# A change to a kernel

A Trainium2 kernel in Tile for eight cores. Each change is traced through the code before it is run; then its result is given, and at the end why.

## The inputs

From the reference program:

~~~python
kernel_name = 'mk_flamingo_gated_d1_seqx_r8_996d9e'
~~~

The reference program's inputs, by name, type and shape, before any split over the cores:

~~~text
x: bfloat16 [64, 128, 128]
ctx_768: bfloat16 [64, 120, 96]
g_xattn: bfloat16 [1]
g_ffn: bfloat16 [1]
L0_xattn_Wq: bfloat16 [128, 128]
L0_xattn_bq: bfloat16 [128]
L0_xattn_Wk: bfloat16 [96, 128]
L0_xattn_bk: bfloat16 [128]
L0_xattn_Wv: bfloat16 [96, 128]
L0_xattn_bv: bfloat16 [128]
L0_xattn_Wo: bfloat16 [128, 128]
L0_xattn_bo: bfloat16 [128]
L0_ffn_n1_w: bfloat16 [128]
L0_ffn_n2_w: bfloat16 [128]
L0_ffn_wq: bfloat16 [128, 128]
L0_ffn_wk: bfloat16 [128, 128]
L0_ffn_wv: bfloat16 [128, 128]
L0_ffn_wo: bfloat16 [128, 128]
L0_ffn_qn_w: bfloat16 [8]
L0_ffn_kn_w: bfloat16 [8]
L0_ffn_gate_w: bfloat16 [4, 128]
L0_ffn_e0_up: bfloat16 [256, 128]
L0_ffn_e0_down: bfloat16 [128, 256]
L0_ffn_e1_w1: bfloat16 [256, 128]
L0_ffn_e1_w2: bfloat16 [256, 128]
L0_ffn_e1_down: bfloat16 [128, 256]
L0_ffn_e2_l1: bfloat16 [256, 128]
L0_ffn_e2_l2: bfloat16 [256, 256]
L0_ffn_e2_l3: bfloat16 [256, 256]
L0_ffn_e2_l4: bfloat16 [128, 256]
L0_ffn_e3_down: bfloat16 [128, 128]
L0_ffn_e3_up: bfloat16 [256, 128]
L0_ffn_e3_out: bfloat16 [128, 256]
~~~

## The kernel

This version passes the check below.

~~~python
import numpy as np
import ml_dtypes
import concourse.tile as tile
from concourse import bass, mybir
AF = mybir.ActivationFunctionType
ALU = mybir.AluOpType
AX = mybir.AxisListType
BF = mybir.dt.bfloat16
F32 = mybir.dt.float32
FH = mybir.dt.float16
CORES = ("core_a", "core_b", "hbm")
NB = 8
GB = 2
NG = NB // GB
T = 128
C = 128
SK = 120
CC = 96
H = 16
HD = 8
SCALE = HD ** -0.5
LN_EPS = 1e-5
RMS_EPS = 1.1920929e-07
BIG = 1e30
HUGE = 3.3895313892515355e38
def input_shard_spec():
    return {"x": (CORES, None, None), "ctx_768": (CORES, None, None)}
def const_tables():
    p = np.arange(128)
    eye = np.eye(128)
    e16 = (p[:, None] // 8 == np.arange(16)[None, :]).astype(np.float64)
    selw = np.zeros((128, 240))
    selw[:, 112:128] = e16
    selT = np.zeros((128, 8, 128))
    for b in range(8):
        selT[16 * b + p // 8, b, p] = 1.0
    cm = np.zeros((128, 4, 64))
    q = np.arange(64)
    cm[0:64] = (p[0:64, None] <= q[None, :])[:, None]
    on1 = np.zeros((128, 56))
    on1[:, 24:32] = 1.0
    on2 = np.zeros((128, 48))
    on2[0:64, 16:24] = 1.0
    on2[64:128, 24:32] = 1.0
    bf = lambda a: a.reshape(128, -1).astype(ml_dtypes.bfloat16)
    mask = (((p // 8) % 4)[:, None] == np.arange(4)[None, :]).astype(np.float32)
    rep = np.zeros((128, 128))
    rep[p % 8, p] = 1.0
    return {
        "f32": np.concatenate([mask, np.full((128, 4), -0.5, np.float32), np.full((128, 16), -1.0, np.float32)], axis=1),
        "fp16": eye.astype(np.float16),
        "eye": np.concatenate([bf(eye), bf(on1)], axis=1),
        "late": np.concatenate([bf(selw), bf(cm), bf(rep), bf(on2)], axis=1),
        "selT": bf(selT),
    }
def kernel(tc, ins, outs):
    nc = tc.nc
    out = outs[0]
    W = {k[3:]: v for k, v in ins.items() if k.startswith("L0_")}
    with (
        tc.sbuf_pool(name="const", bufs=1) as cst,
        tc.sbuf_pool(name="work", bufs=4) as wk,
        tc.sbuf_pool(name="prob", bufs=6) as pp,
        tc.psum_pool(name="pv", bufs=1) as ppv,
        tc.psum_pool(name="mm", bufs=3) as pmm,
    ):
        tab = {k: (nc.inline_tensor(v, name="tab_" + k), v.shape) for k, v in const_tables().items()}
        xs = cst.tile([T, NB, C], BF, name="xs")
        ys = cst.tile([SK, NB, CC], BF, name="ys")
        def load(eng, name, src, shape, dt):
            t = cst.tile(shape, dt, name=name)
            eng.dma_start(out=t[:], in_=src)
            return t
        def ctab(eng, k, dt):
            return load(eng, "k_" + k, tab[k][0][:, :], list(tab[k][1]), dt)
        def xload(g, eng):
            s = slice(g * GB, (g + 1) * GB)
            eng.dma_start(out=xs[:, s, :], in_=ins["x"][s].rearrange("b t c -> t b c"))
        def yload(g, eng):
            s = slice(g * GB, (g + 1) * GB)
            eng.dma_start(out=ys[:, s, :], in_=ins["ctx_768"][s].rearrange("b t c -> t b c"))
        def col(name, n=128, eng=None):
            return load(eng or nc.sync, "c_" + name, W[name][:].unsqueeze(1), [n, 1], BF)
        sy, po = nc.sync, nc.gpsimd
        def part(t, src, eng, a, b):
            eng.dma_start(out=t[:, a:b, :], in_=src[a:b].rearrange("b t c -> t b c"))
        x_in, y_in = ins["x"], ins["ctx_768"]
        part(xs, x_in, sy, 0, 2)
        part(ys, y_in, nc.scalar, 0, 2)
        eye = ctab(sy, "eye", BF)
        ident, on1 = eye[:, 0:128], eye[:, 128:184]
        kf = ctab(nc.scalar, "f32", F32)
        mask, pw4, pw1 = kf[:, 0:4], kf[:, 4:8], kf[:, 8:24]
        wx = {}
        for n, r, e in (("Wk", CC, sy), ("Wv", CC, po), ("Wq", C, po)):
            wx[n] = load(e, "x" + n, W["xattn_" + n][:, :], [r, 128], BF)
        identh = ctab(sy, "fp16", FH)
        bk_b = col("xattn_bk")
        bq_b = col("xattn_bq")
        nc.scalar.preload_act_table_set("natural_log_exp_and_others")
        part(xs, x_in, sy, 2, 8)
        part(ys, y_in, sy, 2, 8)
        gts = cst.tile([128, 2], BF, name="gts")
        po.dma_start(out=gts[:, 0:1], in_=ins["g_xattn"][:].partition_broadcast(128))
        po.dma_start(out=gts[:, 1:2], in_=ins["g_ffn"][:].partition_broadcast(128))
        wx["Wo"] = load(sy, "xWo", W["xattn_Wo"][:, :], [C, 128], BF)
        bv_b = col("xattn_bv")
        bo_r = load(sy, "bo_r", W["xattn_bo"][:].unsqueeze(0), [1, 128], BF)
        wn = {}
        def wload(n, rows, cols, eng):
            blk = max(1, rows // 128)
            p = min(rows, 128)
            wn[n] = load(eng, "n_" + n, W["ffn_" + n].rearrange("(k p) c -> p k c", p=p), [p, blk, cols], BF)
        n1_b = col("ffn_n1_w")
        for n in ("wq", "wk", "wv", "wo"):
            wload(n, 128, 128, sy)
        late = ctab(sy, "late", BF)
        selw, cmask, rep, on2 = late[:, 0:240], late[:, 240:496], late[:, 496:624], late[:, 624:672]
        qkn = cst.tile([8, 2], BF, name="qkn")
        for j, n in enumerate(("ffn_qn_w", "ffn_kn_w")):
            sy.dma_start(out=qkn[:, j:j + 1], in_=W[n][:].unsqueeze(1))
        selT_t = ctab(sy, "selT", BF)
        selT = selT_t[:].rearrange("p (b a) -> p b a", b=8)
        n2row = load(sy, "n2row", W["ffn_n2_w"][:].partition_broadcast(128), [128, 128], BF)
        wload("gate_w", 4, 128, sy)
        for n in ("e2_l1", "e3_up", "e0_up", "e1_w1", "e1_w2"):
            wload(n, 256, 128, sy)
        wload("e2_l2", 256, 256, sy)
        wload("e2_l3", 256, 256, sy)
        wload("e3_down", 128, 128, sy)
        for n in ("e0_down", "e1_down", "e2_l4", "e3_out"):
            wload(n, 128, 256, sy)
        warm = cst.tile([128, 512], BF, name="warm")
        nc.vector.memset(warm[:], 0.0)
        ones1 = cst.tile([1, 128], BF, name="ones1")
        nc.vector.memset(ones1[:], 1.0)
        pv2 = ppv.tile([128, 2, 2, T], F32, name="pv")
        def heat(n):
            for _ in range(n):
                nc.tensor.matmul(pv2[:], lhsT=warm[:, 0:128], rhs=warm[:], start=True, stop=True)
        cb = cst.tile([128, 4], F32, name="cb")
        for i, v in enumerate((LN_EPS, 0.0, RMS_EPS)):
            nc.vector.memset(cb[:, i:i + 1], v)
        vx = cst.tile([SK, 24 + NB * H * 32], FH, name="vx")
        vs = cst.tile([128, 24 + NB * H * 32], FH, name="vs")
        vz = cst.tile([128, 16 + NB * 8 * 32], FH, name="vz")
        def zero(t, margin, n, G):
            a = 0 if G == 0 else margin + G * GB * n * 32
            b = margin + (G + 1) * GB * n * 32
            nc.gpsimd.memset(t[:, a:b].bitcast(F32), 0.0)
        def blocks(t, margin, G, n, off, parts=slice(0, 128)):
            a = margin + G * GB * n * 32
            return t[parts, a:a + GB * n * 32].rearrange("p (n e) -> p n e", e=32)[:, :, off:off + 8]
        zero(vx, 24, H, 0)
        def fcol(src, name, parts=128):
            t = cst.tile([parts, 1], F32, name=name)
            nc.gpsimd.tensor_copy(t[:], src)
            return t
        bkc, bqc = fcol(bk_b[:], "bkc"), fcol(bq_b[:], "bqc")
        n1c = fcol(n1_b[:], "n1c")
        for G in range(1, NG):
            zero(vx, 24, H, G)
        for G in range(NG):
            zero(vs, 24, H, G)
            zero(vz, 16, 8, G)
        tg = cst.tile([128, 2], F32, name="tg")
        wT = {}
        wo_s = wx["Wo"]
        brow = cst.tile([1, 2, 128], BF, name="brow")
        wqk = cst.tile([128, 1], F32, name="wqk")
        yT = cst.tile([CC, NB, SK], BF, name="yT")
        kTx = cst.tile([128, NB, SK], FH, name="kTx")
        x1 = cst.tile([T, NB, C], F32, name="x1")
        mvx = cst.tile([T, NB, 2], F32, name="mvx")
        rsx = cst.tile([T, NB], F32, name="rsx")
        def grp(G):
            return slice(G * GB, (G + 1) * GB)
        def trans(dst, src, kparts):
            idn = identh if src.dtype == FH else ident
            nc.tensor.transpose(dst, src, idn[0:kparts, 0:kparts])
        def heads8(ap):
            return ap.rearrange("p b (h d) -> p (b h) d", d=8)
        def bn(dst, src):
            st = wk.tile([T, 6], F32, name="st")
            nc.vector.bn_stats(st[:], src)
            nc.vector.bn_aggr(dst, st[:])
        def rsqrt_act(dst, src, bias, scale=1.0):
            nc.scalar.activation(dst, src, AF.Ln, scale=scale, bias=cb[:, bias:bias + 1])
            nc.scalar.activation(dst, dst, AF.Exp, scale=-0.5)
        def masked(src):
            dst = wk.tile([128, GB, 4, T], FH, name="qbd")
            for j in range(4):
                nc.vector.tensor_scalar(dst[:, :, j, :], src, mask[:, j:j + 1], None, op0=ALU.mult)
            return dst
        qx, aTx, sop, aTs, mop = {}, {}, {}, {}, {}
        def x_stats(bs):
            for b in bs:
                bn(mvx[:, b, :], xs[:, b, :])
            yield
            rsqrt_act(rsx[:, bs[0]:bs[-1] + 1], mvx[:, bs[0]:bs[-1] + 1, 1], 0)
            yield
        def cross_pre(G):
            gs, bs = grp(G), range(G * GB, (G + 1) * GB)
            ps = pmm.tile([128, GB, 128], BF, name="mm")
            for i, b in enumerate(bs):
                trans(ps[0:CC, i, 0:SK], ys[:, b, :], SK)
            if G == 0:
                for _ in x_stats([0, 1]):
                    pass
            yield
            nc.vector.tensor_copy(yT[:, gs, :], ps[0:CC, :, 0:SK])
            xn = wk.tile([T, GB, C], FH, name="xn")
            for i, b in enumerate(bs):
                nc.vector.tensor_scalar(xn[:, i, :], xs[:, b, :], mvx[:, b, 0:1], rsx[:, b:b + 1],
                                        op0=ALU.subtract, op1=ALU.mult)
            yield
            ps = pmm.tile([128, GB, 128], FH, name="mm")
            for i in range(GB):
                trans(ps[:, i, :], xn[:, i, :], 128)
            kv = pmm.tile([128, 512], F32, name="mm")
            nc.tensor.matmul(kv[:, 0:GB * SK], lhsT=wx["Wk"][:], rhs=yT[:, gs, :], start=True, stop=True)
            yield
            xnT = wk.tile([C, GB, T], FH, name="xnT")
            nc.vector.tensor_copy(xnT[:], ps[:])
            nc.scalar.activation(kTx[:, gs, :], kv[:, 0:GB * SK].rearrange("p (b k) -> p b k", b=GB),
                                 AF.Identity, bias=bkc[:])
            yield
            ps = pmm.tile([128, GB, 128], F32, name="mm")
            nc.tensor.matmul(ps[:], lhsT=wx["Wq"][:], rhs=xnT[:], start=True, stop=True)
            for i, b in enumerate(bs):
                nc.tensor.matmul(kv[0:SK, 256 + 128 * i:384 + 128 * i], lhsT=yT[:, b, :], rhs=wx["Wv"][:],
                                 start=True, stop=True)
            yield
            qT = wk.tile([128, GB, T], FH, name="qT")
            nc.scalar.activation(qT[:], ps[:], AF.Identity, bias=bqc[:])
            yield
            qx[G] = masked(qT[:])
            nc.vector.tensor_copy(blocks(vx, 24, G, H, 0, slice(0, SK)),
                                  kv[0:SK, 256:512].rearrange("p (h d) -> p h d", d=8))
        def cross_S(G, i, half, s):
            for gi in range(2):
                g = 2 * half + gi
                r = slice(32 * g, 32 * g + 32)
                nc.tensor.matmul(s[0:SK, gi, :], lhsT=kTx[r, G * GB + i, :], rhs=qx[G][r, i, :, :],
                                 start=True, stop=True, tile_position=(32 * g, 0))
        def cross_PV(G, i, pv, sm, P):
            for dst, ones in ((pv, False), (sm, True)):
                for j in range(4):
                    for g in range(4):
                        p = 24 + ((G * GB + i) * H + 4 * g + j) * 32 - 8 * j
                        lhsT = on1[0:SK, 24 - 8 * j:56 - 8 * j] if ones else vx[0:SK, p:p + 32]
                        nc.tensor.matmul(dst[32 * g:32 * g + 32, :], lhsT=lhsT,
                                         rhs=P[g // 2][0:SK, g % 2, j * 128:(j + 1) * 128],
                                         start=(j == 0), stop=(j == 3), tile_position=(0, 32 * g),
                                         skip_group_check=True)
        def self_S(G, i, half, s):
            qbd, kn = sop[G][0:2]
            mm = nc.tensor.matmul
            for gi in range(2):
                g = 2 * half + gi
                r = slice(32 * g, 32 * g + 32)
                mm(s[:, gi, 0:256], lhsT=kn[r, i, :], rhs=qbd[r, i, :, 64:128], start=True, stop=True,
                   tile_position=(32 * g, 0), skip_group_check=True)
            for t in range(2):
                for gi in range(2):
                    g = 2 * half + gi
                    r = slice(32 * g, 32 * g + 32)
                    mm(s[64 * t:64 * t + 64, gi, 256:384], lhsT=kn[r, i, 0:64], rhs=qbd[r, i, t::2, 0:64],
                       start=True, stop=True, tile_position=(32 * g, 64 * t), skip_group_check=True)
        def self_mask(p):
            hi = p[64:128, :, 0:384].rearrange("p g (a q) -> p g a q", q=64)
            nc.gpsimd.affine_select(hi, hi, pattern=[[0, 2], [0, 6], [1, 64]], base=0, channel_multiplier=-1,
                                    compare_op=ALU.is_ge, fill=0.0)
            lo = p[0:64, :, 256:384]
            nc.vector.tensor_tensor(lo, lo, cmask[0:64].rearrange("p (g q) -> p g q", g=2), op=ALU.mult)
        def self_PV(G, i, pv, sm, P):
            b = G * GB + i
            mm = nc.tensor.matmul
            for dst, ones in ((pv, False), (sm, True)):
                for j in range(4):
                    for g in range(4):
                        p = 24 + (b * H + 4 * g + j) * 32 - 8 * j
                        lhsT = on1[:, 24 - 8 * j:56 - 8 * j] if ones else vs[:, p:p + 32]
                        mm(dst[32 * g:32 * g + 32, 64:128], lhsT=lhsT,
                           rhs=P[g // 2][:, g % 2, j * 64:(j + 1) * 64],
                           start=(j == 0), stop=(j == 3), tile_position=(0, 32 * g), skip_group_check=True)
                for c in range(2):
                    for g in range(4):
                        p = 16 + (b * 8 + 2 * g + c) * 32 - 16 * c
                        lhsT = on2[:, 16 - 16 * c:48 - 16 * c] if ones else vz[:, p:p + 32]
                        mm(dst[32 * g:32 * g + 32, 0:64], lhsT=lhsT,
                           rhs=P[g // 2][:, g % 2, 256 + 64 * c:320 + 64 * c],
                           start=(c == 0), stop=(c == 1), tile_position=(0, 32 * g), skip_group_check=True)
        def norm(slot, dst, scale=None):
            rec = wk.tile([128, T], F32, name="rec")
            nc.scalar.activation(rec[:], pv2[:, slot, 1], AF.Ln)
            nc.scalar.activation(rec[:], rec[:], AF.Exp, scale=-1.0)
            yield
            if scale is not None:
                nc.vector.scalar_tensor_tensor(dst, pv2[:, slot, 0], scale, rec[:], op0=ALU.mult, op1=ALU.mult)
            else:
                nc.vector.tensor_tensor(dst, pv2[:, slot, 0], rec[:], op=ALU.mult)
        def wtrans(n, scale=None, zero=False, dt=BF):
            src = wn[n]
            p, blk, cols = src.shape[0], src.shape[1], src.shape[2]
            kb = cols // 128
            t = cst.tile([128, kb, blk * p], dt, name="t_" + n)
            if zero:
                nc.gpsimd.memset(t[:, :, 0:32], 0.0)
            ps = pmm.tile([128, kb, blk * p], BF, name="mm")
            for k in range(kb):
                for b in range(blk):
                    trans(ps[:, k, b * p:(b + 1) * p], src[:, b, k * 128:(k + 1) * 128], p)
            yield
            if scale is not None:
                nc.vector.tensor_scalar(t[:], ps[:], scale, None, op0=ALU.mult)
            elif zero:
                nc.vector.tensor_copy(t[:, :, 32:], ps[:, :, 32:])
            else:
                nc.vector.tensor_copy(t[:], ps[:])
            wT[n] = t
            yield
        def consts():
            tge = cst.tile([128, 2], F32, name="tge")
            nc.scalar.activation(tge[:], gts[:], AF.Exp, scale=2.0)
            yield
            nc.vector.tensor_scalar(tge[:], tge[:], 1.0, None, op0=ALU.add)
            nc.vector.reciprocal(tg[:], tge[:])
            nc.vector.tensor_scalar(tg[:], tg[:], -2.0, 1.0, op0=ALU.mult, op1=ALU.add)
            ps = pmm.tile([128, 512], F32, name="mm")
            nc.tensor.matmul(ps[0:1, 0:128], lhsT=bv_b[:], rhs=wo_s[:], start=True, stop=True)
            yield
            bsum = cst.tile([1, 128], F32, name="bsum")
            nc.vector.tensor_tensor(bsum[:], bo_r[:], ps[0:1, 0:128], op=ALU.add)
            nc.vector.tensor_scalar(bsum[:], bsum[:], tg[0:1, 0:1], None, op0=ALU.mult)
            nc.vector.tensor_copy(brow[:, 0], bsum[:])
            nc.vector.tensor_tensor(brow[:, 1], bsum[:], brow[:, 0], op=ALU.subtract)
            yield
            for n in ("wq", "wk", "wv"):
                yield from wtrans(n, scale=n1c[:], dt=FH)
            yield from wtrans("wo", zero=True)
            ps = pmm.tile([128, 512], F32, name="mm")
            nc.tensor.matmul(ps[:, 0:2], lhsT=rep[0:8, :], rhs=qkn[:], start=True, stop=True)
            yield
            qkw = cst.tile([128, 2], F32, name="qkw")
            nc.vector.tensor_copy(qkw[:], ps[:, 0:2])
            nc.vector.tensor_tensor(wqk[:], qkw[:, 0:1], qkw[:, 1:2], op=ALU.mult)
        def moe_weights():
            for n in ("gate_w", "e2_l1", "e3_down", "e0_up", "e1_w1", "e2_l2", "e3_up", "e1_w2", "e2_l3"):
                yield from wtrans(n)
            for n in ("e0_down", "e1_down", "e3_out", "e2_l4"):
                yield from wtrans(n, zero=True)
        def chain_a(G):
            gs, bs = grp(G), range(G * GB, (G + 1) * GB)
            aT = aTx[G]
            ps = pmm.tile([T, GB, C], F32, name="mm")
            nc.tensor.matmul(ps[:], lhsT=ident, rhs=xs[:, gs, :], start=True, stop=False)
            for k in range(2):
                nc.tensor.matmul(ps[:], lhsT=ones1[:], rhs=brow[:, k].unsqueeze(1).to_broadcast([1, GB, 128]),
                                 start=False, stop=False)
            for i in range(GB):
                nc.tensor.matmul(ps[:, i, :], lhsT=aT[:, i, :], rhs=wo_s[:], start=False, stop=(i == GB - 1))
            yield
            nc.scalar.copy(x1[:, gs, :], ps[:])
            yield
            mv = wk.tile([T, GB, 2], F32, name="mv")
            for i, b in enumerate(bs):
                bn(mv[:, i, :], x1[:, b, :])
            rv = wk.tile([T, 2, GB], F32, name="rv")
            nc.vector.tensor_scalar(rv[:, 0], mv[:, :, 1], LN_EPS, None, op0=ALU.add)
            nc.vector.tensor_scalar(rv[:, 1], mv[:, :, 1], 1.0 + RMS_EPS, RMS_EPS * LN_EPS,
                                    op0=ALU.mult, op1=ALU.add)
            yield
            rsqrt_act(rv[:], rv[:], 1)
            yield
            hh = wk.tile([T, GB, C], FH, name="hh")
            for i, b in enumerate(bs):
                nc.vector.tensor_scalar(hh[:, i, :], x1[:, b, :], mv[:, i, 0:1], rv[:, 1, i:i + 1],
                                        op0=ALU.subtract, op1=ALU.mult)
            z = wk.tile([T, GB, C], F32, name="z")
            for i, b in enumerate(bs):
                nc.gpsimd.tensor_scalar(z[:, i, :], x1[:, b, :], mv[:, i, 0:1], rv[:, 0, i:i + 1],
                                        op0=ALU.subtract, op1=ALU.mult)
            yield
            ps = pmm.tile([128, GB, 128], FH, name="mm")
            for i in range(GB):
                trans(ps[:, i, :], hh[:, i, :], 128)
            yield
            hT = wk.tile([C, GB, T], FH, name="hT")
            nc.vector.tensor_copy(hT[:], ps[:])
            yield
            ps = pmm.tile([128, 2, GB, T], F32, name="mm")
            for a, n in enumerate(("wq", "wk")):
                nc.tensor.matmul(ps[:, a], lhsT=wT[n][:, 0, :], rhs=hT[:], start=True, stop=True)
            yield
            raw = wk.tile([128, 2, GB, T], FH, name="raw")
            nc.scalar.copy(raw[:], ps[:])
            ps = pmm.tile([128, 2, GB, 128], F32, name="mm")
            for i in range(GB):
                nc.tensor.matmul(ps[:, 0, i, :], lhsT=hT[:, i, :], rhs=wT["wv"][:, 0, :], start=True, stop=True)
            for i in range(GB):
                nc.tensor.matmul(ps[64:128, 1, i, :], lhsT=hT[:, i, 0:64], rhs=wT["wv"][:, 0, :],
                                 start=True, stop=True, tile_position=(0, 64))
            yield
            sq = wk.tile([128, 2, GB, T], FH, name="sq")
            nc.vector.tensor_tensor(sq[:], raw[:], raw[:], op=ALU.mult)
            nc.vector.tensor_copy(blocks(vs, 24, G, H, 0), heads8(ps[:, 0]))
            nc.gpsimd.tensor_copy(
                blocks(vz, 16, G, 8, 0, slice(0, 64)),
                blocks(vs, 24, G, H, 0, slice(0, 64)).rearrange("p (c t) d -> p c t d", t=2)[:, :, 0, :])
            nc.vector.tensor_copy(
                blocks(vz, 16, G, 8, 8, slice(64, 128)),
                ps[64:128, 1].rearrange("p b (c t d) -> p (b c) t d", t=2, d=8)[:, :, 1, :])
            yield
            ps = pmm.tile([128, T], F32, name="mm")
            n = 2 * GB
            for k in range(n):
                nc.tensor.matmul(ps[:], lhsT=selw[:, 112 - 16 * k:240 - 16 * k], rhs=sq[:, k // GB, k % GB, :],
                                 start=(k == 0), stop=(k == n - 1))
            yield
            rs = wk.tile([128, T], F32, name="rs")
            nc.scalar.activation(rs[:], ps[:], AF.Ln, scale=1.0 / HD, bias=cb[:, 2:3])
            rsb = wk.tile([128, T], FH, name="rsb")
            nc.scalar.activation(rsb[:], rs[:], AF.Exp, scale=-0.5)
            yield
            ps = pmm.tile([128, 2, GB, T], F32, name="mm")
            for k in range(n):
                nc.tensor.matmul(ps[:, k // GB, k % GB, :], lhsT=selT[:, k, :], rhs=rsb[:], start=True, stop=True)
            yield
            qn = wk.tile([128, GB, T], FH, name="qT")
            nc.vector.tensor_tensor(qn[:], raw[:, 0], ps[:, 0], op=ALU.mult)
            kn = wk.tile([128, GB, T], FH, name="kn")
            nc.vector.scalar_tensor_tensor(kn[:], raw[:, 1], wqk[:, 0:1], ps[:, 1], op0=ALU.mult, op1=ALU.mult)
            yield
            sop[G] = (masked(qn[:]), kn, z)
        def chain_b(G):
            gs, z, aT = grp(G), sop[G][2], aTs[G]
            ps = pmm.tile([T, GB, C], F32, name="mm")
            for i in range(GB):
                nc.tensor.matmul(ps[:, i, :], lhsT=aT[:, i, :], rhs=wT["wo"][:, 0, :], start=True, stop=True)
            yield
            x2 = wk.tile([T, GB, C], F32, name="x2")
            nc.vector.tensor_tensor(x2[:], z[:], ps[:], op=ALU.add)
            mv = wk.tile([T, GB, 2], F32, name="mv2")
            for i in range(GB):
                bn(mv[:, i, :], x2[:, i, :])
            ms = wk.tile([T, GB], F32, name="ms")
            nc.vector.tensor_tensor(ms[:], mv[:, :, 0], mv[:, :, 0], op=ALU.mult)
            nc.vector.tensor_tensor(ms[:], ms[:], mv[:, :, 1], op=ALU.add)
            yield
            r3 = wk.tile([T, GB], F32, name="r3")
            if G < NG - 1:
                rsqrt_act(r3[:], ms[:], 2)
            else:
                nc.gpsimd.tensor_scalar(r3[:], ms[:], RMS_EPS, None, op0=ALU.add)
                nc.gpsimd.tensor_tensor(r3[:], r3[:], pw4[:, 0:GB], op=ALU.pow)
            yield
            xf = wk.tile([T, GB, C], FH, name="xf")
            for i in range(GB):
                nc.vector.scalar_tensor_tensor(xf[:, i, :], x2[:, i, :], r3[:, i:i + 1], n2row[:],
                                               op0=ALU.mult, op1=ALU.mult)
            base = wk.tile([T, GB, C], F32, name="base")
            nc.gpsimd.tensor_scalar(base[:], x2[:], tg[:, 1:2], None, op0=ALU.mult)
            nc.gpsimd.tensor_tensor(base[:], base[:], x1[:, gs, :], op=ALU.add)
            yield
            ps = pmm.tile([128, GB, 128], FH, name="mm")
            for i in range(GB):
                trans(ps[:, i, :], xf[:, i, :], 128)
            yield
            xfT = wk.tile([C, GB, T], FH, name="xfT")
            nc.vector.tensor_copy(xfT[:], ps[:])
            mop[G] = [xfT, base]
            yield
            if G % 2:
                yield from gates(G // 2)
        gw = {}
        def gates(Q):
            gp, n4 = nc.vector, 2 * GB
            ps = pmm.tile([T, n4, 4], F32, name="mm")
            for i in range(n4):
                nc.tensor.matmul(ps[:, i, :], lhsT=mop[2 * Q + i // GB][0][:, i % GB, :],
                                 rhs=wT["gate_w"][:, 0, :], start=True, stop=True)
            yield
            t4 = lambda nm: wk.tile([T, n4, 4], F32, name=nm)
            bc4 = lambda a: a.unsqueeze(2).to_broadcast([T, n4, 4])
            lg = t4("lg")
            gp.tensor_scalar(lg[:], ps[:], -HUGE, HUGE, op0=ALU.max, op1=ALU.min)
            mx = wk.tile([T, n4], F32, name="mx")
            gp.tensor_reduce(mx[:], lg[:], axis=AX.X, op=ALU.max)
            d = t4("gd")
            gp.tensor_tensor(d[:], lg[:], bc4(mx[:]), op=ALU.subtract)
            yield
            e = t4("ge")
            if Q == 0:
                nc.scalar.activation(e[:], d[:], AF.Exp)
            else:
                th = t4("gth")
                nc.scalar.activation(th[:], d[:], AF.Tanh, scale=0.5)
            rk = t4("grk")
            gp.memset(rk[:], 0.0)
            for s in range(1, 4):
                n = 4 - s
                ge = t4("gge")
                gp.tensor_tensor(ge[:, :, 0:n], lg[:, :, 0:n], lg[:, :, s:4], op=ALU.is_ge)
                gp.tensor_tensor(rk[:, :, s:4], rk[:, :, s:4], ge[:, :, 0:n], op=ALU.add)
                gp.scalar_tensor_tensor(rk[:, :, 0:n], rk[:, :, 0:n], 1.0, ge[:, :, 0:n],
                                        op0=ALU.add, op1=ALU.subtract)
            yield
            if Q == 1:
                den = t4("gden")
                gp.tensor_scalar(den[:], th[:], -1.0, 1.0, op0=ALU.mult, op1=ALU.add)
                gp.reciprocal(den[:], den[:])
                gp.scalar_tensor_tensor(e[:], th[:], 1.0, den[:], op0=ALU.add, op1=ALU.mult)
            sel = t4("gsel")
            gp.scalar_tensor_tensor(sel[:], rk[:], 1.5, e[:], op0=ALU.is_lt, op1=ALU.mult)
            den2 = t4("gden2")
            gp.scalar_tensor_tensor(den2[:], e[:], 1e-8, sel[:], op0=ALU.mult, op1=ALU.add)
            sm = wk.tile([T, n4], F32, name="gsm")
            gp.tensor_reduce(sm[:], den2[:], axis=AX.X, op=ALU.add)
            gp.reciprocal(sm[:], sm[:])
            gp.tensor_scalar(sm[:], sm[:], tg[:, 1:2], None, op0=ALU.mult)
            w = t4("gw")
            gp.tensor_tensor(w[:], sel[:], bc4(sm[:]), op=ALU.mult)
            gw[Q] = w
        active = []
        class Job:
            def __init__(self, gen, then=None):
                self.gen, self.then, self.done = gen, then, False
            def step(self):
                if self.done:
                    return False
                try:
                    next(self.gen)
                except StopIteration:
                    self.done = True
                    if self.then:
                        self.then()
                return True
            def finish(self):
                n = 0
                while self.step():
                    n += 1
                if n:
                    print("FORCED", n, self.gen.__name__)
        def start(gen, then=None):
            j = Job(gen, then)
            active.append(j)
            return j
        def advance():
            for j in list(active):
                j.step()
                if j.done:
                    active.remove(j)
        pre, ca = {}, {}
        units = [(k, G, i, h) for k in "cs" for G in range(NG) for i in range(GB) for h in range(2)]
        nu = len(units)
        s_t, p_t, pv_t = {}, {}, {}
        def emit_S(u):
            k, G, i, h = units[u]
            (pre if k == "c" else ca)[G].finish()
            s_t[u] = psc.tile([128, 2, 512], F32, name="sc")
            (cross_S if k == "c" else self_S)(G, i, h, s_t[u])
        def emit_exp(u):
            k, G, i, h = units[u]
            p = pp.tile([128, 2, 512], BF, name="p")
            parts, width = (SK, 512) if k == "c" else (128, 384)
            nc.scalar.activation(p[0:parts, :, 0:width], s_t.pop(u)[0:parts, :, 0:width], AF.Exp, scale=SCALE)
            if k == "s":
                self_mask(p)
            p_t[u] = p
        def emit_PV(u):
            k, G, i, h = units[u]
            (cross_PV if k == "c" else self_PV)(G, i, pv2[:, i, 0], pv2[:, i, 1], [p_t.pop(u - 1), p_t.pop(u)])
            if i == 0:
                (aTx if k == "c" else aTs)[G] = wk.tile([C, GB, T], FH, name="aT" + k)
            dst = (aTx if k == "c" else aTs)[G][:, i, :]
            def then():
                if k == "c":
                    ca[G] = start(chain_a(G))
                else:
                    start(chain_b(G))
            start(norm(i, dst, tg[:, 0:1] if k == "c" else None), then if i == GB - 1 else None)
        res = [cst.tile([T, GB, C], BF, name=f"res{G}") for G in range(NG)]
        every = [cst.tile([T, 8, GB * C], BF, name=f"every{G}") for G in range(NG)]
        outv = out.rearrange("(r g b) t c -> g b t r c", g=NG, b=GB)
        def exchange(G):
            with tc.collective(replica_groups=[list(range(8))], shared_outs=[every[G][:]], sems=1) as cc:
                (recv,) = cc.sems
                inc = cc.remote_dma_broadcast_einops(every[G][:], res[G][:].rearrange("p b c -> p (b c)"),
                                                     remote_sem=recv, repeat="R p f -> S p R f")
                cc.wait_inc(recv, inc, acquire=[every[G][:]])
            ev = every[G][:].rearrange("p r (b c) -> b p r c", b=GB)
            for b in range(GB):
                nc.sync.dma_start(out=outv[G, b], in_=ev[b])
        N = GB * T
        blk = lambda t: [t[:, k, :] for k in range(t.shape[1])]
        def ups(wn_, rhs_blocks, nblk):
            ps = pmo.tile([128, 2, N], F32, name="up")
            for o in range(nblk):
                for k, r in enumerate(rhs_blocks):
                    nc.tensor.matmul(ps[:, o, :], lhsT=wT[wn_][:, k, o * 128:(o + 1) * 128], rhs=r,
                                     start=(k == 0), stop=(k == len(rhs_blocks) - 1))
            return ps
        def down(G, e, hid, dn, last=False):
            ps = pmm.tile([T, GB, C], F32, name="mm")
            for i in range(GB):
                for k in range(2):
                    nc.tensor.matmul(ps[:, i, :], lhsT=hid[:, k, i * T:(i + 1) * T], rhs=wT[dn][:, k, :],
                                     start=(k == 0), stop=(k == 1))
            yield
            base, w = mop[G][1], gw[G // 2]
            for i in range(GB):
                acc = base[:, i, :]
                nc.vector.scalar_tensor_tensor(res[G][:, i, :] if last else acc, ps[:, i, :],
                                               w[:, (G % 2) * GB + i, e:e + 1], acc, op0=ALU.mult, op1=ALU.add)
            if last:
                exchange(G)
        def moe_units(G):
            st = {}
            def xr():
                mop_ready(G)
                return [mop[G][0][:].rearrange("p b t -> p (b t)")]
            def unit(nm, wname, src, nblk, after=None):
                def pe():
                    st["ps" + nm] = ups(wname, xr() if src is None else blk(st[src]), nblk)
                def act():
                    t = wk.tile([128, nblk, N], BF, name=nm)
                    nc.scalar.activation(t[:], st["ps" + nm][:, 0:nblk, :], AF.Gelu)
                    st[nm] = t
                    if after:
                        start(after())
                return pe, act
            def pe_g():
                st["w1"] = ups("e1_w1", xr(), 2)
                st["w2"] = ups("e1_w2", xr(), 2)
            def act_g():
                t1 = wk.tile([128, 2, N], BF, name="t1")
                nc.scalar.activation(t1[:], st["w1"][:], AF.Tanh, scale=0.5)
                def rest():
                    u1 = wk.tile([128, 2, N], BF, name="u1")
                    nc.vector.scalar_tensor_tensor(u1[:], t1[:], 1.0, st["w1"][:], op0=ALU.add, op1=ALU.mult)
                    h1 = wk.tile([128, 2, N], BF, name="h1")
                    nc.vector.scalar_tensor_tensor(h1[:], u1[:], 0.5, st["w2"][:], op0=ALU.mult, op1=ALU.mult)
                    yield
                    yield from down(G, 1, h1, "e1_down")
                start(rest())
            return [
                unit("a2", "e2_l1", None, 2),
                unit("a3", "e3_down", None, 1),
                unit("h0", "e0_up", None, 2, lambda: down(G, 0, st["h0"], "e0_down")),
                (pe_g, act_g),
                unit("b2", "e2_l2", "a2", 2),
                unit("h3", "e3_up", "a3", 2, lambda: down(G, 3, st["h3"], "e3_out")),
                unit("h2", "e2_l3", "b2", 2, lambda: down(G, 2, st["h2"], "e2_l4", last=True)),
            ]
        def mop_ready(G):
            while G not in mop:
                assert active
                advance()
        ET = mybir.EngineType
        with tc.manual_schedule(engines={ET.PE, ET.Activation, ET.DVE}):
            with tc.psum_pool(name="sc", bufs=2) as psc:
                pre[0] = Job(cross_pre(0))
                heat(7)
                for n in (3, 2, 2, 3, 3, 2):
                    pre[0].step()
                    heat(n)
                pre[0].finish()
                emit_S(0)
                start(x_stats(list(range(2, NB))))
                start(consts())
                for u in range(nu):
                    k, G, i, h = units[u]
                    if k == "c" and i == 0 and h == 0 and G + 1 < NG:
                        pre[G + 1] = start(cross_pre(G + 1))
                    if u == 0:
                        emit_exp(0)
                        advance()
                    if u == nu // 2:
                        start(moe_weights())
                    if u + 1 < nu:
                        emit_S(u + 1)
                    if u > 0:
                        emit_exp(u)
                        advance()
                    for v in range(max(0, u - 2), u + 1):
                        if v in p_t and units[v][3] == 1 and u - v >= (1 if units[v][0] == "c" else 2):
                            emit_PV(v)
                    advance()
                for v in sorted(p_t):
                    if units[v][3] == 1:
                        emit_PV(v)
            with tc.psum_pool(name="up", bufs=4, reuse_waits="tile") as pmo:
                mu = [un for G in range(NG) for un in moe_units(G)]
                for n in range(len(mu) + 1):
                    if n < len(mu):
                        mu[n][0]()
                    if n >= 1:
                        mu[n - 1][1]()
                    advance()
                while active:
                    advance()
~~~

## The check

Each version is built for the chip and then run in the instruction-level simulator with its race detector on. The run must end, and the outputs must be finite and agree with the reference within bounds. A version can fail by a data race, a semaphore race, a deadlock, NaN or inf, wrong values, a read of memory that it has not written, or a refusal by the build. The simulator fills memory that was never written with NaN and refuses most reads of bytes that still belong to an earlier tile. Tile gives a tile its slot at its first write; tiles of one tag take their slots in the order in which the code first writes them, while other ready work may be reordered; a deadlock over slots is found when the kernel is built.

## Change 1, to the kernel above

~~~diff
--- before.py
+++ after.py
@@ -213,30 +213,30 @@
             for i, b in enumerate(bs):
                 nc.vector.tensor_scalar(xn[:, i, :], xs[:, b, :], mvx[:, b, 0:1], rsx[:, b:b + 1],
                                         op0=ALU.subtract, op1=ALU.mult)
-            yield
+            yield 1
             ps = pmm.tile([128, GB, 128], FH, name="mm")
             for i in range(GB):
                 trans(ps[:, i, :], xn[:, i, :], 128)
+            yield 1
+            xnT = wk.tile([C, GB, T], FH, name="xnT")
+            nc.vector.tensor_copy(xnT[:], ps[:])
             kv = pmm.tile([128, 512], F32, name="mm")
             nc.tensor.matmul(kv[:, 0:GB * SK], lhsT=wx["Wk"][:], rhs=yT[:, gs, :], start=True, stop=True)
-            yield
-            xnT = wk.tile([C, GB, T], FH, name="xnT")
-            nc.vector.tensor_copy(xnT[:], ps[:])
-            nc.scalar.activation(kTx[:, gs, :], kv[:, 0:GB * SK].rearrange("p (b k) -> p b k", b=GB),
-                                 AF.Identity, bias=bkc[:])
-            yield
-            ps = pmm.tile([128, GB, 128], F32, name="mm")
-            nc.tensor.matmul(ps[:], lhsT=wx["Wq"][:], rhs=xnT[:], start=True, stop=True)
             for i, b in enumerate(bs):
                 nc.tensor.matmul(kv[0:SK, 256 + 128 * i:384 + 128 * i], lhsT=yT[:, b, :], rhs=wx["Wv"][:],
                                  start=True, stop=True)
+            yield 1
+            nc.scalar.activation(kTx[:, gs, :], kv[:, 0:GB * SK].rearrange("p (b k) -> p b k", b=GB),
+                                 AF.Identity, bias=bkc[:])
+            nc.vector.tensor_copy(blocks(vx, 24, G, H, 0, slice(0, SK)),
+                                  kv[0:SK, 256:512].rearrange("p (h d) -> p h d", d=8))
+            ps = pmm.tile([128, GB, 128], F32, name="mm")
+            nc.tensor.matmul(ps[:], lhsT=wx["Wq"][:], rhs=xnT[:], start=True, stop=True)
             yield
             qT = wk.tile([128, GB, T], FH, name="qT")
             nc.scalar.activation(qT[:], ps[:], AF.Identity, bias=bqc[:])
             yield
             qx[G] = masked(qT[:])
-            nc.vector.tensor_copy(blocks(vx, 24, G, H, 0, slice(0, SK)),
-                                  kv[0:SK, 256:512].rearrange("p (h d) -> p h d", d=8))
         def cross_S(G, i, half, s):
             for gi in range(2):
                 g = 2 * half + gi
@@ -319,11 +319,11 @@
             else:
                 nc.vector.tensor_copy(t[:], ps[:])
             wT[n] = t
-            yield
+            yield 1
         def consts():
             tge = cst.tile([128, 2], F32, name="tge")
             nc.scalar.activation(tge[:], gts[:], AF.Exp, scale=2.0)
-            yield
+            yield 1
             nc.vector.tensor_scalar(tge[:], tge[:], 1.0, None, op0=ALU.add)
             nc.vector.reciprocal(tg[:], tge[:])
             nc.vector.tensor_scalar(tg[:], tg[:], -2.0, 1.0, op0=ALU.mult, op1=ALU.add)
@@ -335,7 +335,7 @@
             nc.vector.tensor_scalar(bsum[:], bsum[:], tg[0:1, 0:1], None, op0=ALU.mult)
             nc.vector.tensor_copy(brow[:, 0], bsum[:])
             nc.vector.tensor_tensor(brow[:, 1], bsum[:], brow[:, 0], op=ALU.subtract)
-            yield
+            yield 1
             for n in ("wq", "wk", "wv"):
                 yield from wtrans(n, scale=n1c[:], dt=FH)
             yield from wtrans("wo", zero=True)
@@ -345,11 +345,9 @@
             qkw = cst.tile([128, 2], F32, name="qkw")
             nc.vector.tensor_copy(qkw[:], ps[:, 0:2])
             nc.vector.tensor_tensor(wqk[:], qkw[:, 0:1], qkw[:, 1:2], op=ALU.mult)
-        def moe_weights():
-            for n in ("gate_w", "e2_l1", "e3_down", "e0_up", "e1_w1", "e2_l2", "e3_up", "e1_w2", "e2_l3"):
-                yield from wtrans(n)
-            for n in ("e0_down", "e1_down", "e3_out", "e2_l4"):
-                yield from wtrans(n, zero=True)
+        def moe_weights(names):
+            for n in names:
+                yield from wtrans(n, zero=n in ("e0_down", "e1_down", "e3_out", "e2_l4"))
         def chain_a(G):
             gs, bs = grp(G), range(G * GB, (G + 1) * GB)
             aT = aTx[G]
@@ -381,18 +379,18 @@
             for i, b in enumerate(bs):
                 nc.gpsimd.tensor_scalar(z[:, i, :], x1[:, b, :], mv[:, i, 0:1], rv[:, 0, i:i + 1],
                                         op0=ALU.subtract, op1=ALU.mult)
-            yield
+            yield 1
             ps = pmm.tile([128, GB, 128], FH, name="mm")
             for i in range(GB):
                 trans(ps[:, i, :], hh[:, i, :], 128)
             yield
             hT = wk.tile([C, GB, T], FH, name="hT")
             nc.vector.tensor_copy(hT[:], ps[:])
-            yield
+            yield 1
             ps = pmm.tile([128, 2, GB, T], F32, name="mm")
             for a, n in enumerate(("wq", "wk")):
                 nc.tensor.matmul(ps[:, a], lhsT=wT[n][:, 0, :], rhs=hT[:], start=True, stop=True)
-            yield
+            yield 1
             raw = wk.tile([128, 2, GB, T], FH, name="raw")
             nc.scalar.copy(raw[:], ps[:])
             ps = pmm.tile([128, 2, GB, 128], F32, name="mm")
@@ -422,7 +420,7 @@
             nc.scalar.activation(rs[:], ps[:], AF.Ln, scale=1.0 / HD, bias=cb[:, 2:3])
             rsb = wk.tile([128, T], FH, name="rsb")
             nc.scalar.activation(rsb[:], rs[:], AF.Exp, scale=-0.5)
-            yield
+            yield 1
             ps = pmm.tile([128, 2, GB, T], F32, name="mm")
             for k in range(n):
                 nc.tensor.matmul(ps[:, k // GB, k % GB, :], lhsT=selT[:, k, :], rhs=rsb[:], start=True, stop=True)
@@ -462,7 +460,7 @@
             base = wk.tile([T, GB, C], F32, name="base")
             nc.gpsimd.tensor_scalar(base[:], x2[:], tg[:, 1:2], None, op0=ALU.mult)
             nc.gpsimd.tensor_tensor(base[:], base[:], x1[:, gs, :], op=ALU.add)
-            yield
+            yield 1
             ps = pmm.tile([128, GB, 128], FH, name="mm")
             for i in range(GB):
                 trans(ps[:, i, :], xf[:, i, :], 128)
@@ -470,8 +468,8 @@
             xfT = wk.tile([C, GB, T], FH, name="xfT")
             nc.vector.tensor_copy(xfT[:], ps[:])
             mop[G] = [xfT, base]
-            yield
             if G % 2:
+                yield 1
                 yield from gates(G // 2)
         gw = {}
         def gates(Q):
@@ -524,30 +522,34 @@
             gw[Q] = w
         active = []
         class Job:
-            def __init__(self, gen, then=None):
-                self.gen, self.then, self.done = gen, then, False
+            def __init__(self, gen, then=None, fast=False, need=1):
+                self.gen, self.then, self.done, self.fast = gen, then, False, fast
+                self.need, self.held = need, 0
             def step(self):
-                if self.done:
-                    return False
+                if self.done or self.need and sum(j.held for j in active if j is not self) >= 3:
+                    return
                 try:
-                    next(self.gen)
+                    self.held, self.need = self.need, None
+                    self.need = next(self.gen) or 0
                 except StopIteration:
-                    self.done = True
+                    self.done, self.held = True, 0
                     if self.then:
                         self.then()
-                return True
             def finish(self):
                 n = 0
-                while self.step():
+                while not self.done:
+                    advance()
                     n += 1
                 if n:
                     print("FORCED", n, self.gen.__name__)
-        def start(gen, then=None):
-            j = Job(gen, then)
+        def start(gen, then=None, fast=False, need=1):
+            j = Job(gen, then, fast, need)
             active.append(j)
             return j
-        def advance():
+        def advance(fast_only=False):
             for j in list(active):
+                if fast_only and not j.fast:
+                    continue
                 j.step()
                 if j.done:
                     active.remove(j)
@@ -565,8 +567,6 @@
             p = pp.tile([128, 2, 512], BF, name="p")
             parts, width = (SK, 512) if k == "c" else (128, 384)
             nc.scalar.activation(p[0:parts, :, 0:width], s_t.pop(u)[0:parts, :, 0:width], AF.Exp, scale=SCALE)
-            if k == "s":
-                self_mask(p)
             p_t[u] = p
         def emit_PV(u):
             k, G, i, h = units[u]
@@ -576,10 +576,10 @@
             dst = (aTx if k == "c" else aTs)[G][:, i, :]
             def then():
                 if k == "c":
-                    ca[G] = start(chain_a(G))
+                    ca[G] = start(chain_a(G), fast=G >= 2)
                 else:
-                    start(chain_b(G))
-            start(norm(i, dst, tg[:, 0:1] if k == "c" else None), then if i == GB - 1 else None)
+                    start(chain_b(G), fast=G == NG - 1)
+            start(norm(i, dst, tg[:, 0:1] if k == "c" else None), then if i == GB - 1 else None, fast=True, need=0)
         res = [cst.tile([T, GB, C], BF, name=f"res{G}") for G in range(NG)]
         every = [cst.tile([T, 8, GB * C], BF, name=f"every{G}") for G in range(NG)]
         outv = out.rearrange("(r g b) t c -> g b t r c", g=NG, b=GB)
@@ -641,15 +641,15 @@
                     nc.vector.scalar_tensor_tensor(u1[:], t1[:], 1.0, st["w1"][:], op0=ALU.add, op1=ALU.mult)
                     h1 = wk.tile([128, 2, N], BF, name="h1")
                     nc.vector.scalar_tensor_tensor(h1[:], u1[:], 0.5, st["w2"][:], op0=ALU.mult, op1=ALU.mult)
-                    yield
+                    yield 1
                     yield from down(G, 1, h1, "e1_down")
-                start(rest())
+                start(rest(), need=0)
             return [
                 unit("a2", "e2_l1", None, 2),
                 unit("a3", "e3_down", None, 1),
                 unit("h0", "e0_up", None, 2, lambda: down(G, 0, st["h0"], "e0_down")),
+                unit("b2", "e2_l2", "a2", 2),
                 (pe_g, act_g),
-                unit("b2", "e2_l2", "a2", 2),
                 unit("h3", "e3_up", "a3", 2, lambda: down(G, 3, st["h3"], "e3_out")),
                 unit("h2", "e2_l3", "b2", 2, lambda: down(G, 2, st["h2"], "e2_l4", last=True)),
             ]
@@ -660,43 +660,48 @@
         ET = mybir.EngineType
         with tc.manual_schedule(engines={ET.PE, ET.Activation, ET.DVE}):
             with tc.psum_pool(name="sc", bufs=2) as psc:
-                pre[0] = Job(cross_pre(0))
+                pre[0] = start(cross_pre(0))
                 heat(7)
                 for n in (3, 2, 2, 3, 3, 2):
                     pre[0].step()
                     heat(n)
                 pre[0].finish()
                 emit_S(0)
-                start(x_stats(list(range(2, NB))))
-                start(consts())
+                start(x_stats(list(range(2, NB))), need=0)
+                start(consts(), need=0)
                 for u in range(nu):
                     k, G, i, h = units[u]
                     if k == "c" and i == 0 and h == 0 and G + 1 < NG:
-                        pre[G + 1] = start(cross_pre(G + 1))
+                        pre[G + 1] = start(cross_pre(G + 1), fast=True)
+                    if u == 8:
+                        start(moe_weights(("gate_w", "e2_l1", "e3_down", "e2_l2", "e1_w1", "e2_l3")))
+                    if u == 12:
+                        start(moe_weights(("e0_up", "e3_up", "e1_w2", "e0_down", "e3_out", "e1_down", "e2_l4")))
+                    if u > 0 and u + 1 < nu:
+                        emit_S(u + 1)
+                    emit_exp(u)
+                    if u and units[u - 1][0] == "s":
+                        self_mask(p_t[u - 1])
+                    advance()
                     if u == 0:
-                        emit_exp(0)
+                        emit_S(1)
+                    for v in list(p_t):
+                        if units[v][3] == 1 and u - v == (1 if units[v][0] == "c" else 2):
+                            emit_PV(v)
+                    advance(fast_only=True)
+                self_mask(p_t[nu - 1])
+                for v in sorted(p_t):
+                    if v in p_t and units[v][3] == 1:
                         advance()
-                    if u == nu // 2:
-                        start(moe_weights())
-                    if u + 1 < nu:
-                        emit_S(u + 1)
-                    if u > 0:
-                        emit_exp(u)
-                        advance()
-                    for v in range(max(0, u - 2), u + 1):
-                        if v in p_t and units[v][3] == 1 and u - v >= (1 if units[v][0] == "c" else 2):
-                            emit_PV(v)
-                    advance()
-                for v in sorted(p_t):
-                    if units[v][3] == 1:
                         emit_PV(v)
             with tc.psum_pool(name="up", bufs=4, reuse_waits="tile") as pmo:
                 mu = [un for G in range(NG) for un in moe_units(G)]
-                for n in range(len(mu) + 1):
-                    if n < len(mu):
-                        mu[n][0]()
-                    if n >= 1:
-                        mu[n - 1][1]()
+                mu[0][0]()
+                mu[1][0]()
+                for n in range(len(mu)):
+                    mu[n][1]()
+                    if n + 2 < len(mu):
+                        mu[n + 2][0]()
                     advance()
                 while active:
                     advance()
~~~

### Trace

1. The diff, hunk by hunk.
 - `cross_pre`: `yield 1` marks segments that open a `"mm"` tile. `kv` moves after the `xnT` copy, the Wv matmuls move up, and the `vx` copy moves before the Wq matmul.
 - `wtrans` and `consts`: some `yield` become `yield 1`. `moe_weights(names)` takes a list.
 - `chain_a`, `chain_b`: more `yield 1`. The last plain yield in `chain_b` goes under `if G % 2`.
 - `Job`, `start`, `advance`: `need`, `held`, `fast`. A job with `need` waits when others hold 3. `finish` loops over `advance()`.
 - `emit_exp` loses `self_mask`. `norm` jobs, `chain_a(G>=2)` and `chain_b(3)` become fast.
 - MoE: `b2` goes before `(pe_g, act_g)`, and `rest` gets `need=0`.
 - Main loop: `pre[G+1]` is fast, weights start at u = 8 and 12, masks come one unit late, and the second `advance()` becomes `advance(fast_only=True)`. The MoE loop issues two units ahead.

2. `cross_pre` bank use. The `ps` of the `xn` transposes is read by `xnT` before `kv` opens. `kv` takes K in columns 0:240 and V in 256:512 of one 2 KiB bank, each matmul with `start=True`. The Trainium skill's PSUM page says such a matmul clears written-bits of the bank, not data. Nothing accumulates there, so the sums stay. The `kv` readers are issued before the segment ends, and `qx` is still last. This closes.

3. Can the `held` gate spin for ever in `finish`? A job is admitted when the others hold at most 2, so the counted total is at most 3. A holder sees at most 2 others, so it always moves, and jobs with `need` 0 are never stopped. The loop ends.

4. Is every `"mm"` opening counted? `chain_a` has a plain `yield` before `ps = pmm.tile([128, T], F32, name="mm")`, the `selw` matmuls, so that tile is uncounted. With `chain_a(0)` starting during u = 5, its segment 11 falls in the full advance of u = 14. There `moe1` copies out, `chain_a(1)` opens its transpose and `moe2` opens one, while `chain_a(2)` still has its first tile: four tiles for three slots. The next ACT work for `chain_a(2)` in that same advance is `nc.scalar.copy(x1[:, gs, :], ps[:])`. It needs only matmuls already queued, so PE waits and then gets a slot. No cycle is shown.

5. Late masks and the probability slots. For u = 17, `self_mask(p_t[16])` runs. `PV(17)` comes at u = 19, after both masks. At the end p30 is masked at u = 31 and p31 by `self_mask(p_t[nu - 1])`. At most four `p` tiles are live out of six. The two `sc` slots hold unit u and u+1, with the exp of u−1 already issued. This closes.

6. MoE order. `b2` needs `a2`, whose act is at n = 0, and pe of b2 is at n = 1. `h2` needs `b2`: act at n = 3, pe at n = 4. At n = 4 the live `up` tiles are w1, w2, h3, h2, which is four of four, and `rest` reads w1 and w2 in that advance. `chain_b(1)` starts at u = 26 and reaches its tenth segment, `gw[Q] = w`, in the advance of n = 3. `down` for h0 reads `gw[0]` in that same advance but later in `active`. This closes narrowly.

7. Now the first trips of the main loop, with the fast flag. Does `pre[1]` read anything that a slower job writes? `cross_pre(1)` calls `x_stats` itself only `if G == 0`, so its statistics come from `start(x_stats(list(range(2, NB))), need=0)`, which is not fast. That job has two segments: `bn(mvx[:, b, :], xs[:, b, :])`, then after `yield` the `rsqrt_act(rsx[:, 2:8], ...)`.

8. Before the loop, `pre[0]` has seven segments: six by `step()`, the last through `finish()`. That `finish()` precedes the start of `x_stats`, so `x_stats` has made no step. `emit_S(0)` likewise advances nothing, and it too comes before that start.

9. Trip u = 0.
 - `pre[1] = start(cross_pre(1), fast=True)` is appended after `x_stats` and `consts`.
 - `emit_exp(0)`, then the full `advance()`: `x_stats` does segment 1 (mvx columns for batches 2 to 7), `consts` segment 1, `pre[1]` segment 1 (the ys transposes).
 - `emit_S(1)` finds `pre[0].done`, so no forced advance follows.
 - `advance(fast_only=True)` skips `x_stats` by `if fast_only and not j.fast: continue`. `pre[1]` has `need` 0 after its plain yield, so segment 2 runs: `nc.vector.tensor_scalar(xn[:, i, :], xs[:, b, :], mvx[:, b, 0:1], rsx[:, b:b + 1], ...)` for b = 2, 3.

10. Who has written `rsx[:, 2:4]` by then? `pre[0]` wrote columns 0:2. The only other writer, segment 2 of `x_stats`, is traced in the full advance of u = 1, later in program order. Tile's dependencies follow the traced order, so the later write becomes write-after-read against this use and cannot precede it. `rsx` is a single-slot const tile with no memset. Before the change, u = 0 held two full advances, and `x_stats` segment 2 ran ahead of `pre[1]` segment 2 in the second. That cover is gone.

11. A middle and a last trip for the same read: `pre[2]` starts at u = 4 and `pre[3]` at u = 8, both after u = 1, so their columns 4 to 7 are written. Only batches 2 and 3 are hit. Their never-written columns hold the simulator's NaN fill, which would carry through `xn`, q and the exchange if the read itself were not stopped.

12. Weighing: the slot overrun of step 4 clears by ACT's own order, and the tight `gw` order holds. The read of `rsx[:, 2:4]` before its write is fixed by program order on every schedule and falls very early. The forecast is a failure as a read of never-written memory; NaN further on is the second form it could take.

Verdict before the run: it reads memory that it has not written, or goes out of bounds (chance of passing: 4 in 100).

### Result

The version read memory that it had not written, or went out of bounds.

~~~text
concourse.bass_interp.WorkerFailure: Worker process crashed during simulation: 1 (exit code 1), 2 (exit code 1), 3 (exit code 1), 4 (exit code 1), 5 (exit code 1), 6 (exit code 1), 7 (exit code 1), 8 (exit code 1)
Worker 1 raised RuntimeError: Attempt to read data for sbuf tensor rsx_223 (id: 58) accessed memory that's uninitialized
(The other workers' errors are in this exception's `raised`, and on stderr.)
~~~

## Trying a fix

Steps 9 and 10 found this fault: rsx_223 in the message is the tile rsx, and the unwritten bytes are its columns 2:4. A repair must trace segment 2 of x_stats before segment 2 of pre[1]; letting x_stats join the fast-only advance, where it stands earlier in active, does that.

~~~diff
--- before.py
+++ after.py
@@ -668,5 +668,5 @@
                 pre[0].finish()
                 emit_S(0)
-                start(x_stats(list(range(2, NB))), need=0)
+                start(x_stats(list(range(2, NB))), fast=True, need=0)
                 start(consts(), need=0)
                 for u in range(nu):
~~~

In trip u = 0 the fast-only advance now steps x_stats first, so rsx columns 2 to 7 are written before pre[1] reads two of them. The job opens no "mm" tile, so the held count is unchanged. The other fast readers look covered: tg is written at u = 1 and norm first reads it at u = 3. The failing version already built, so a slot deadlock is unlikely; a value or race fault hidden behind the early crash remains possible. Chance of passing: 87 in 100.

The patched version passed the check.

The run confirms that the earlier trace order ends the read of unwritten bytes, and that no hidden fault failed this check; the patched version was not run on a chip. The patch cures the fault. It gives up one thing: `x_stats` no longer sits out the fast-only advance, so its `rsqrt_act` is traced in trip u = 0, ahead of `emit_exp(1)` instead of after it.

## Why change 1 failed

Tile draws its dependencies from the traced order, so a read traced before its only writer is never made to wait for it; the checker's written-memory rule only reports that. Before the change, trip u = 0 had two full advances with `x_stats` ahead of `pre[1]` in `active`. On a chip the failing version would scale batches 2 and 3 by stale SBUF bytes (not run).

The trace in hindsight. The forecast was right, and steps 9 and 10 decided it. The message names the tensor but no columns; the columns follow from the code.

Step 4 is right that segment 11 of `chain_a(0)` falls in the full advance of u = 14, but it is false in "`chain_a(1)` opens its transpose" there. PV(3) is issued in u = 4, and the second `norm` job starts `chain_a(0)` in the full advance of u = 5. Its first segment runs at u = 6, and the `finish()` calls inside `emit_S(8)` at u = 7 and `emit_S(12)` at u = 11 each force one more full advance, which brings segment 11 to u = 14.

`chain_a(1)` is started at u = 9 and is held back at u = 10, where `chain_a(0)`, `pre[3]` and the first `moe_weights` job hold three. Its first segment runs in the forced advance of u = 11, so u = 14 gives it segment 5, and its transpose is segment 6. The tally at u = 14 is therefore three tiles for three slots, not four. Step 12 repeats the error where it speaks of "the slot overrun of step 4". The patched version keeps those yields, so whatever overrun they allow did not fail the check.

To carry over. When jobs are split into those stepped by every advance and those skipped by some, list what each fast job reads and check that every write it needs from another job, above all from a slower one, is traced before the first read, starting with the first trip.
